# A change to a kernel

A Trainium2 kernel in raw Bass. Each change is traced through the code before it is run; then its result is given, and at the end why.

## The inputs

From the reference program:

~~~python
kernel_name = 'mk_sandwich_d1_jaxref_r4_e679bc'
_drawn_inputs = setup_inputs
def setup_inputs(seed: int=0):
    np.random.seed(seed)
    _w = jnp.asarray
    def _L0_attn_setup():
        import jax, jax.numpy as jnp
        import numpy as np
        HIDDEN = 512
        N_HEADS = 16
        HEAD_DIM = HIDDEN // N_HEADS
        BATCH = 2
        SEQ = 512
        key = jax.random.key(seed)
        ks = jax.random.split(key, 9)
        std = HIDDEN ** (-0.5)
        inp = {'hidden_states': jax.random.normal(ks[0], (BATCH, SEQ, HIDDEN), dtype=jnp.float32), 'q_w': jax.random.normal(ks[1], (HIDDEN, HIDDEN), dtype=jnp.float32) * std, 'k_w': jax.random.normal(ks[2], (HIDDEN, HIDDEN), dtype=jnp.float32) * std, 'v_w': jax.random.normal(ks[3], (HIDDEN, HIDDEN), dtype=jnp.float32) * std, 'o_w': jax.random.normal(ks[4], (HIDDEN, HIDDEN), dtype=jnp.float32) * std, 'q_b': jnp.zeros((HIDDEN,), dtype=jnp.float32), 'k_b': jnp.zeros((HIDDEN,), dtype=jnp.float32), 'v_b': jnp.zeros((HIDDEN,), dtype=jnp.float32), 'o_b': jnp.zeros((HIDDEN,), dtype=jnp.float32)}
        return inp
    _L0_attn_in = _L0_attn_setup()
    def _L0_ffn_setup():
        import jax, jax.numpy as jnp
        import numpy as np
        HIDDEN = 512
        INTER = 2048
        BATCH, LOCAL_SEQ = (2, 1024)
        key = jax.random.key(seed)
        k1, k2, k3 = jax.random.split(key, 3)
        h_shard = jax.random.normal(k1, (BATCH, LOCAL_SEQ, HIDDEN), dtype=jnp.float32)
        w_gate_up = jax.random.normal(k2, (2 * INTER, HIDDEN), dtype=jnp.float32) * 0.02
        w_down = jax.random.normal(k3, (HIDDEN, INTER), dtype=jnp.float32) * 0.02
        return {'h_shard': h_shard, 'w_gate_up': w_gate_up, 'w_down': w_down}
    _L0_ffn_in = _L0_ffn_setup()
    _d = {'L0_attn_hidden_states': _L0_attn_in['hidden_states'], 'L0_attn_q_w': _L0_attn_in['q_w'], 'L0_attn_k_w': _L0_attn_in['k_w'], 'L0_attn_v_w': _L0_attn_in['v_w'], 'L0_attn_o_w': _L0_attn_in['o_w'], 'L0_attn_q_b': _L0_attn_in['q_b'], 'L0_attn_k_b': _L0_attn_in['k_b'], 'L0_attn_v_b': _L0_attn_in['v_b'], 'L0_attn_o_b': _L0_attn_in['o_b'], 'L0_ffn_w_gate_up': _L0_ffn_in['w_gate_up'], 'L0_ffn_w_down': _L0_ffn_in['w_down']}
    _x0 = _d['L0_attn_hidden_states']
    _d['L0_attn_hidden_states'] = jax.random.normal(jax.random.fold_in(jax.random.key(seed), 1), (2, 1024, 512), dtype=_x0.dtype)
    del _x0
    return _d
def setup_inputs(seed=0):
    import zlib
    import numpy as np
    out = dict(_drawn_inputs(seed))
    spreads = {'L0_attn_q_b': (0.0, 0.1),
     'L0_attn_k_b': (0.0, 0.1),
     'L0_attn_v_b': (0.0, 0.1),
     'L0_attn_o_b': (0.0, 0.1)}
    factors = {}
    for name, (base, spread) in spreads.items():
        noise = np.random.default_rng([zlib.crc32(name.encode()), seed]).standard_normal(out[name].shape)
        drawn = base * np.exp(spread * noise) if base else spread * noise
        out[name] = jnp.asarray(drawn.astype(out[name].dtype))
    for name, factor in factors.items():
        out[name] = (out[name] * factor).astype(out[name].dtype)
    return out
~~~

## The kernel

This version passes the check below. Parts that the changes do not touch are left out, as marked.

~~~python
import concourse.bass as bass
from concourse import mybir
from contextlib import ExitStack
import numpy as np
F32 = mybir.dt.float32
F32R = mybir.dt.float32r
BF16 = mybir.dt.bfloat16
ALU = mybir.AluOpType
ACT = mybir.ActivationFunctionType
AX = mybir.AxisListType
P = 128
BATCH, SEQ, HID = 2, 1024, 512
HEADS, HD = 16, 32
INTER = 2048
KT = HID // P
TT = SEQ // P
CH = 512
NCH = SEQ // CH
UNITS = HEADS // 2
QK_ROWS = 3 * HD
ROWS = QK_ROWS + 2
SCALE = float(1.0 / np.sqrt(np.float32(HD)))
MASKED = -1.0e30
EPS = 1e-5
RING = 4
X_SLOTS = 4
FIRST_CHUNKS = (5, 6)
DMA = 16
CHUNKS = INTER // P
BLK = 512
BLOCKS = BATCH * SEQ // BLK
BT = BLK // P
GU = 2 * P
STEPS = [(c, kt, max(0, kt * P - c * CH)) for c in range(NCH) for kt in range((c + 1) * CH // P)]
NST = len(STEPS)
CHUNK_END = [max(j for j, s in enumerate(STEPS) if s[0] == c) for c in range(NCH)]
MAXES = [(h, t, 1) for h in range(2) for t in range(TT // 2)] + [(h, t, 2) for h in range(2) for t in range(TT // 2, TT)]
MAX_OFF = [sum(m[2] for m in MAXES[:n]) for n in range(len(MAXES))]
BANKS_MAX = sum(m[2] for m in MAXES)
EARLY = TT
PROJECT_STEP = max(j for j, st in enumerate(STEPS) if st[0] == 0 or st[1] < TT // 2) - 1
DONE = (2, 4, 6, 8, 9, 10, 11, 13, 15, 16, 16, 16)
BEFORE = DONE[PROJECT_STEP]
SPLIT_K = 2
STACK_DMAS = 2 * 6
ALL_UNITS = BATCH * UNITS
LAG_X = 2
AHEAD_X = 3
START = [("X", t) for t in range(AHEAD_X)]
for _t in range(AHEAD_X, TT):
    START += [("V", _t - AHEAD_X), ("X", _t)]
START += [("P", c) for c in range(NCH)]
for _t in range(TT):
    START += [("V", TT - AHEAD_X + _t)] if _t < AHEAD_X else []
    START += [("X", TT + _t)]
USE_P0 = START.index(("P", 0))
PER_UNIT = BANKS_MAX + NCH + 2 * NCH
OFF_PROJ = (MAX_OFF[BEFORE], PER_UNIT - 2)
AHEAD_V = 3
LAG_T = 2
MID = [("V", t) for t in range(AHEAD_V)]
END = []
for _t in range(TT + LAG_T):
    for _seq in (MID, END):
        if _t < TT:
            _seq.append(("O", _t))
        if _seq is MID and _t + AHEAD_V < TT:
            _seq.append(("V", _t + AHEAD_V))
        if _t >= LAG_T:
            _seq.append(("T", _t - LAG_T))
assert (2 * PER_UNIT) % RING == 0
def use_body(g):
    return len(START) + (g + 1) * PER_UNIT + (len(MID) if g >= UNITS else 0) - (2 * NCH if g == ALL_UNITS - 1 else 0)
USE_MID = use_body(UNITS - 1) + PER_UNIT
USE_END = use_body(ALL_UNITS - 1)
USES = USE_END + len(END)
def use_of_xt(e):
    return START.index(("X", e))
def use_of(kind, b, t):
    if kind == "V" and b == 0:
        return START.index(("V", t))
    if kind == "V" or b == 0:
        return USE_MID + MID.index((kind, t))
    return USE_END + END.index((kind, t))
def norm_no(b, t, second):
    n = (2 * TT - 1 if t == TT - 1 else 2 * t + 2) if second else (0 if t == 0 else 2 * t - 1)
    return BATCH * TT + b * 2 * TT + n
NORMS = 3 * BATCH * TT
def at(const, per, i):
    return const if i is None else i * per + const
def build(nc, x, qk_w, v_w, o_w, v_b, o_b, gu_w, dn_w, x1_dram, out):
    ctx = ExitStack()
    with ctx:
        def sb(stack, name, shape, dt=F32):
            return stack.enter_context(nc.sbuf_tensor(name, shape, dt))
        def sem(name):
            return ctx.enter_context(nc.semaphore(name))
# ... lines 98 to 116 left out
            k_stack = sb(att, "k_stack", [P, 2, 2, SEQ], F32R)
# ... lines 118 to 152 left out
        ps = ctx.enter_context(nc.psum_tensor("ps", [P, 8, CH], F32))
        ps_cols = ps.rearrange("p b c -> p (b c)")
        ST_BANK, ACC_BANK = RING, RING + 2
        G_BANK, U_BANK = 4, 6
        consts_loaded = sem("consts_loaded")
        consts_made = sem("consts_made")
# ... lines 159 to 164 left out
        vo_hi_done = sem("vo_hi_done")
        vo_split = sem("vo_split")
        qk_loaded = [sem(f"qk_loaded{s}") for s in range(2)]
        qk_split = sem("qk_split")
        pool_hi = sem("pool_hi")
        bank_full = sem("bank_full")
        bank_free = sem("bank_free")
# ... lines 172 to 207 left out
        def _(sp):
            sp.dma_start(v_bias[:, :], v_b.partition_broadcast(P)).then_inc(consts_loaded, DMA)
            sp.dma_start(o_bias[:, :], o_b.partition_broadcast(P)).then_inc(consts_loaded, DMA)
            def load_x(n):
                before = n - X_SLOTS
                if before >= 4 * TT:
                    sp.wait_ge(out_ready, before - 4 * TT + 1)
                elif before >= 2 * TT:
                    sp.wait_ge(x1_ready, before - 2 * TT + 1)
                elif before >= 0:
                    sp.wait_ge(xn_ready, before + 1)
                e = n % (2 * TT)
                src = x1_dram if n >= 4 * TT else x
                sp.dma_start(x_in[:, n % X_SLOTS, :], src[e * P:(e + 1) * P, :]).then_inc(x_loaded[n % X_SLOTS], DMA)
            def load_qk(g, i=None):
                if g >= 2:
                    sp.wait_ge(bank_free, at(use_body(g - 2) - PER_UNIT, 2 * PER_UNIT, i))
                u = g % UNITS
                src = qk_w[u] if i is None else qk_w[bass.ds(i * 2 + u, 1)].rearrange("a p n -> (a p) n")
                sp.dma_start(qk_raw[:, g % 2, :], src).then_inc(qk_loaded[g % 2], DMA)
            def load_stack(g, c, i=None):
                s = g % 2
                cols = slice(c * CH, (c + 1) * CH)
                for h in range(2):
                    q, k = slice(h * HD, (h + 1) * HD), slice((2 + h) * HD, (3 + h) * HD)
                    for stack, rows, part in ((q_stack, q, (st_hi, st_lo, st_hi)), (k_stack, k, (st_hi, st_hi, st_lo))):
                        for n, src in enumerate(part):
                            sp.dma_start(stack[n * HD:(n + 1) * HD, s, h, cols].bitcast(F32), src[rows, c, :].bitcast(F32)).then_inc(stack_loaded[s][c], DMA)
            def body(g, i=None):
                if 0 <= g < ALL_UNITS - 2:
                    load_qk(g + 2, i)
                if g + 1 < ALL_UNITS:
                    sp.wait_ge(bank_free, USE_P0 + NCH if g < 0 else at(use_body(g), 2 * PER_UNIT, i))
                    load_stack(g + 1, 1, i)
                if g + 2 < ALL_UNITS:
                    sp.wait_ge(bank_free, at(use_body(g) + OFF_PROJ[0] + 1, 2 * PER_UNIT, i))
                    load_stack(g + 2, 0, i)
            def residual(b, before):
                for t in range(X_SLOTS):
                    load_x((2 + b) * TT + t)
                before()
                for t in range(TT):
                    e = b * TT + t
                    sp.wait_ge(x1_ready, e + 1)
                    sp.dma_start(x1_dram[e * P:(e + 1) * P, :], x1[:, e % 2, :]).then_inc(x1_stored[e % 2], DMA)
                    if t + X_SLOTS < TT:
                        load_x((2 + b) * TT + t + X_SLOTS)
            for n in range(X_SLOTS):
                load_x(n)
                if n == 1:
                    sp.dma_start(vo_raw[:, 0], v_w).then_inc(vo_loaded[0], DMA)
                    load_qk(0)
                    load_qk(1)
            sp.dma_start(vo_raw[:, 1], o_w).then_inc(vo_loaded[1], DMA)
            for n in range(X_SLOTS, TT + X_SLOTS):
                load_x(n)
            sp.wait_ge(vo_split, 1)
            sp.wait_ge(bank_free, USE_P0 + 1)
            load_stack(0, 0)
            for n in range(TT + X_SLOTS, 2 * TT):
                load_x(n)
            sp.wait_ge(vo_split, 2)
            body(-1)
            for b in range(BATCH):
                with sp.Fori(0, UNITS // 2 - 1) as i:
                    for s in range(2):
                        body(b * UNITS + s, i)
                body(b * UNITS + UNITS - 2)
                body(b * UNITS + UNITS - 1)
                if b + 1 < BATCH:
                    residual(b, lambda: None)
            def load_w(n, c, i=None):
# ... lines 280 to 282 left out
                if n >= 2:
                    sp.wait_ge(gu_split, at(n - 1, 2, i))
                sp.dma_start(gu_raw[:, s], gu).then_inc(gu_loaded[s], DMA)
                if n >= 2:
                    sp.wait_ge(dn_split, at(n - 1, 2, i))
                sp.dma_start(dn_raw[:, s], dn).then_inc(dn_loaded[s], DMA)
            def first_weights():
                sp.wait_ge(p_used, NST * ALL_UNITS)
                load_w(0, 0)
                load_w(1, 1)
            residual(BATCH - 1, first_weights)
            for s in range(2):
                sp.wait_ge(x1_stored[s], DMA * BATCH * TT // 2)
            def finish(blk):
                for t in range(BT):
                    load_x(2 * BATCH * TT + blk * BT + t)
                for t in range(BT):
                    e = blk * BT + t
                    sp.wait_ge(out_ready, e + 1)
                    sp.dma_start(out[e * P:(e + 1) * P, :], out_t[:, e % 2, :]).then_inc(out_stored[e % 2], DMA)
            for blk in range(BLOCKS):
                n0 = blk * CHUNKS
# ... lines 305 to 312 left out
            for s in range(2):
                sp.wait_ge(out_stored[s], DMA * BLOCKS * BT // 2)
        @block.gpsimd
        def _(pool):
            nc.gpsimd.memset(ident[:, :], 0.0).then_inc(pool_hi, 1)
            nc.gpsimd.memset(mask_q[:, :], 0.0).then_inc(pool_hi, 1)
            nc.gpsimd.memset(mask_k[:, :], 0.0).then_inc(pool_hi, 1)
            nc.gpsimd.memset(ones[:, :], 1.0).then_inc(pool_hi, 1)
            nc.gpsimd.memset(eps[:, :], EPS).then_inc(pool_hi, 1)
            nc.gpsimd.memset(m_cols[:, :, :, :].bitcast(F32), 0.0).then_inc(pool_hi, 1)
            pool.wait_ge(pool_hi, 6)
            nc.gpsimd.memset(k_stack[QK_ROWS:ROWS, :, :, :].bitcast(F32), 1.0).then_inc(pool_hi, 1)
            pool.wait_ge(pool_hi, 7)
            nc.gpsimd.affine_select(out=ident[:, :], in_=ident[:, :], compare_op=ALU.not_equal, fill=1.0,
                                    base=0, pattern=[[-1, P]], channel_multiplier=1).then_inc(pool_hi, 1)
            nc.gpsimd.affine_select(out=mask_q[:, :], in_=mask_q[:, :], compare_op=ALU.is_ge, fill=MASKED,
                                    base=0, pattern=[[-1, P]], channel_multiplier=1).then_inc(pool_hi, 1)
            nc.gpsimd.affine_select(out=mask_k[:, :], in_=mask_k[:, :], compare_op=ALU.is_ge, fill=MASKED,
                                    base=0, pattern=[[1, P]], channel_multiplier=-1).then_inc(pool_hi, 1)
            pool.wait_ge(pool_hi, 10)
            nc.gpsimd.tensor_copy(ident_bf[:, :], ident[:, :]).then_inc(consts_made, 1)
            made = [10]
            def split(hi, lo, raw, done):
                nc.gpsimd.tensor_copy(hi, raw).then_inc(pool_hi, 1)
                made[0] += 1
                pool.wait_ge(pool_hi, made[0])
                nc.gpsimd.tensor_tensor(lo, raw, hi.bitcast(F32), ALU.subtract).then_inc(done, 1)
            def qk_rest(g, i=None):
                pool.wait_ge(qk_hi_done, at(g + 1, 2, i))
                nc.gpsimd.tensor_tensor(qk_lo[:, g % 2], qk_raw[:, g % 2, 0:KT * P], qk_hi[:, g % 2].bitcast(F32),
                                        ALU.subtract).then_inc(qk_split, 1)
            def pair_values(g, i=None):
                if g >= 2:
                    pool.wait_ge(p_used, at(NST * (g - 1), 2 * NST, i))
                u = g % UNITS
                cols = bass.ds(i * (4 * HD) + u * 2 * HD, 2 * HD) if i is not None else slice(u * 2 * HD, (u + 1) * 2 * HD)
                nc.gpsimd.tensor_copy(v_pair[:, g % 2], v[:, :, cols]).then_inc(v_paired, 1)
            def gu_rest(n, i=None):
                s = n % 2
                pool.wait_ge(gu_hi_done, at(n + 1, 2, i))
                nc.gpsimd.tensor_tensor(gu_lo[:, s], gu_raw[:, s], gu_hi[:, s].bitcast(F32), ALU.subtract).then_inc(gu_split, 1)
            def dn_rest(n, i=None):
                s = n % 2
                pool.wait_ge(dn_hi_done, at(n + 1, 2, i))
                nc.gpsimd.tensor_tensor(dn_lo[:, s], dn_raw[:, s], dn_hi[:, s].bitcast(F32), ALU.subtract).then_inc(dn_split, 1)
            for n, (hi, lo) in enumerate(((vw_hi, vw_lo), (ow_hi, ow_lo))):
                pool.wait_ge(vo_hi_done, n + 1)
                nc.gpsimd.tensor_tensor(lo[:, :, :], vo_raw[:, n], hi[:, :, :].bitcast(F32), ALU.subtract).then_inc(vo_split, 1)
                if n == 0:
                    qk_rest(0)
                    qk_rest(1)
            for b in range(BATCH):
                g0 = b * UNITS
                if b == 0:
                    pool.wait_ge(bank_free, use_of("V", b, TT - 1) + 1)
                    pair_values(g0)
                with pool.Fori(0, UNITS // 2 - 1) as i:
# ... lines 370 to 372 left out
                for u in (UNITS - 2, UNITS - 1):
                    if b + 1 < BATCH:
                        qk_rest(g0 + u + 2)
                    if u == UNITS - 2:
                        pair_values(g0 + UNITS - 1)
                pool.wait_ge(bank_full, use_body(g0 + UNITS - 3) + PER_UNIT)
                for k in range(KT - 1):
                    pool.wait_ge(normalised, NCH * (g0 + 2 * k + 2))
                    split(xt_hi[:, b, k, :], xt_lo[:, b, k, :], attn[:, k, :], attn_split)
                for t in range(TT):
                    e = b * TT + t
                    n = 2 * TT + e
                    pool.wait_ge(x_loaded[n % X_SLOTS], DMA * (n // X_SLOTS + 1))
                    pool.wait_ge(y_ready, e + 1)
                    if e >= 2:
# ... lines 388 to 402 left out
        def _(act):
            def root(n, slot, tiles=1):
                act.wait_ge(var_ready, n + 1 if tiles == 1 else NORMS + tiles * (n + 1 - NORMS))
                nc.scalar.activation(std[:, slot:slot + tiles], mv[:, slot:slot + tiles, 1], ACT.Sqrt, bias=eps[:, :]).then_inc(std_ready, 1)
            def hi_of_xt(b, t, use):
                act.wait_ge(bank_full, use + 1)
                nc.scalar.activation(xt_hi[:, b, :, t * P:(t + 1) * P], ps[:, use % RING].rearrange("p (k c) -> p k c", k=KT),
                                     ACT.Copy).then_inc(xt_hi_ready, 1)
            def hi_of_proj(g, c, use, i=None):
                act.wait_ge(bank_full, at(use + 1, 2 * PER_UNIT, i))
                if g >= 1:
                    act.wait_ge(stack_loaded[(g - 1) % 2][c], at(DMA * STACK_DMAS * ((g - 1) // 2 + 1), DMA * STACK_DMAS, i))
                nc.scalar.activation(st_hi[:, c, :], ps[:, use % RING], ACT.Identity, bias=qk_raw[:, g % 2, KT * P:]).then_inc(st_hi_ready, 1)
            def hi_of_vo(n, hi):
                act.wait_ge(vo_loaded[n], DMA)
                nc.scalar.activation(hi[:, :, :], vo_raw[:, n], ACT.Copy).then_inc(vo_hi_done, 1)
            def hi_of_qk(g, i=None):
                s = g % 2
                act.wait_ge(qk_loaded[s], at(DMA * (g // 2 + 1), DMA, i))
                nc.scalar.activation(qk_hi[:, s].rearrange("p k n -> p (k n)"), qk_raw[:, s, 0:KT * P], ACT.Copy).then_inc(qk_hi_done, 1)
            def exps(g, j, i=None):
                c, kt, off = STEPS[j]
                for h in range(2):
                    act.wait_ge(score_full, at(2 * NST * g + 2 * j + h + 1, 4 * NST, i))
                    if g * NST + j >= 2 and h == 0:
                        act.wait_ge(p_used, at(NST * g + j - 1, 2 * NST, i))
                    nc.scalar.activation(probs[:, j % 2, h, 0:CH - off], ps[:, ST_BANK + h, 0:CH - off], ACT.Exp,
                                         scale=SCALE).then_inc(p_ready, 1)
            def copy_acc(g, c, i=None):
                act.wait_ge(p_used, at(NST * g + CHUNK_END[c] + 1, 2 * NST, i))
                if g and c == 0:
                    act.wait_ge(normalised, at(NCH * g, 2 * NCH, i))
                rows = slice(c * 2 * HD, (c + 1) * 2 * HD)
                nc.scalar.activation(outs[rows, :], ps[0:2 * HD, ACC_BANK + c], ACT.Copy).then_inc(acc_read, 1)
                nc.scalar.activation(sums[rows, :], ps[2 * HD:4 * HD, ACC_BANK + c], ACT.Copy).then_inc(acc_read, 1)
            def hi_of_attn(b, c):
                g = (b + 1) * UNITS - 1
                act.wait_ge(bank_full, use_body(g - 2) + PER_UNIT)
                act.wait_ge(normalised, NCH * g + c + 1)
                cols = slice(c * CH, (c + 1) * CH)
                nc.scalar.activation(xt_hi[:, b, KT - 1, cols], attn[:, KT - 1, cols], ACT.Copy).then_inc(attn_hi_ready, 1)
            def max_rows(g, use, i=None):
                for c in range(NCH):
                    act.wait_ge(bank_full, at(use + c + 1, 2 * PER_UNIT, i))
                    nc.scalar.activation(q_stack[QK_ROWS:ROWS, g % 2, 0, c * CH:(c + 1) * CH], ps[0:2, (use + c) % RING], ACT.Copy).then_inc(m_rows0, 1)
            def body(g, i=None):
                use = use_body(g)
                projected = g + 2 < ALL_UNITS
                for j in range(NST if g >= 0 else 0):
                    exps(g, j, i)
                    if projected and j == 1:
                        hi_of_qk(g + 2, i)
                    if projected and j == PROJECT_STEP + 1:
                        hi_of_proj(g + 2, 0, use + OFF_PROJ[0], i)
                    if g == ALL_UNITS - 1 and j == PROJECT_STEP:
                        copy_acc(g, 0, i)
                    if g == ALL_UNITS - 1 and j == NST - 2:
                        hi_of_attn(g // UNITS, 0)
                if projected and g < 0:
                    hi_of_proj(g + 2, 0, use + OFF_PROJ[0], i)
                if 0 <= g < ALL_UNITS - 1:
                    copy_acc(g, 0, i)
                if g >= 0:
                    copy_acc(g, 1, i)
                if g + 1 < ALL_UNITS:
                    max_rows(g + 1, use + BANKS_MAX + (2 if projected else 0), i)
                if projected:
                    hi_of_proj(g + 2, 1, use + OFF_PROJ[1], i)
            def residual(b, extra):
                for t in range(TT + LAG_T):
                    if t < TT:
                        root(norm_no(b, t, False), 0)
                    if 1 <= t <= TT:
                        root(norm_no(b, t - 1, True), 1)
                    if t >= LAG_T:
                        hi_of_xt(b, t - LAG_T, use_of("T", b, t - LAG_T))
                    extra(t)
            act.wait_ge(consts_loaded, 2 * DMA)
            act.wait_ge(consts_made, 1)
            for e in range(2 * TT + LAG_X):
                if e < 2 * TT:
                    root(e, e % 2)
                if e >= LAG_X:
                    d = e - LAG_X
                    hi_of_xt(d // TT, d % TT, use_of_xt(d))
                    if d == TT - 1:
                        for c in range(NCH):
                            hi_of_proj(0, c, USE_P0 + c)
                if e == 3:
                    hi_of_vo(0, vw_hi)
                elif e in (4, 5):
                    hi_of_qk(e - 4)
                elif e == 6:
                    hi_of_vo(1, ow_hi)
            body(-1)
            def silus(n, i=None):
                s = n % 2
                act.wait_ge(gu_full, at(2 * n + 1, 4, i))
                if n >= 2:
                    act.wait_ge(h_ready, at(n - 1, 2, i))
                nc.scalar.activation(silu[:, s, :], ps[:, G_BANK + s], ACT.Silu).then_inc(silu_ready, 1)
            def hi_of_gu(n, i=None):
                s = n % 2
                act.wait_ge(gu_loaded[s], at(DMA * (n // 2 + 1), DMA, i))
                if n >= 2:
                    act.wait_ge(gu_full, at(2 * n - 2, 4, i))
                nc.scalar.activation(gu_hi[:, s], gu_raw[:, s], ACT.Copy).then_inc(gu_hi_done, 1)
            def hi_of_dn(n, i=None):
                s = n % 2
                act.wait_ge(dn_loaded[s], at(DMA * (n // 2 + 1), DMA, i))
                if n >= 2:
                    act.wait_ge(down_done, at(n - 1, 2, i))
                nc.scalar.activation(dn_hi[:, s], dn_raw[:, s], ACT.Copy).then_inc(dn_hi_done, 1)
            def first_weights(t):
                if t in (2, 4):
                    hi_of_gu(t // 2 - 1)
                elif t == 5:
                    hi_of_dn(0)
# ... lines 521 to 551 left out
        def _(vec):
            n_dve = [0]
            def step(ins):
                n_dve[0] += 1
                ins.then_inc(dve, 1)
                vec.wait_ge(dve, n_dve[0])
            def moments(src, slot):
                step(nc.vector.bn_stats(stats[:, slot, :], src))
                nc.vector.bn_aggr(mv[:, slot, :], stats[:, slot, :]).then_inc(var_ready, 1)
            def normed(dst, src, n, slot):
                vec.wait_ge(std_ready, n + 1)
                step(nc.vector.reciprocal(rstd[:, slot:slot + 1], std[:, slot:slot + 1]))
                return nc.vector.tensor_scalar(dst, src, mv[:, slot, 0:1], rstd[:, slot:slot + 1], ALU.subtract, ALU.mult)
            tiles_lo = [0]
            def lo_of_xt(b, t, use):
                tiles_lo[0] += 1
                vec.wait_ge(xt_hi_ready, tiles_lo[0])
                cols = slice(t * P, (t + 1) * P)
                nc.vector.tensor_tensor(xt_lo[:, b, :, cols], ps[:, use % RING].rearrange("p (k c) -> p k c", k=KT),
                                        xt_hi[:, b, :, cols].bitcast(F32), ALU.subtract).then_inc(bank_free, 1)
            def lo_of_proj(g, c, use, i=None, banks=2):
                vec.wait_ge(st_hi_ready, at(NCH * g + c + 1, 2 * NCH, i))
                nc.vector.scalar_tensor_tensor(st_lo[:, c, :], ps[:, use % RING], qk_raw[:, g % 2, KT * P:], st_hi[:, c, :].bitcast(F32),
                                               ALU.add, ALU.subtract).then_inc(bank_free, banks)
            def values(b, t):
                use = use_of("V", b, t)
                vec.wait_ge(bank_full, use + 1)
                if b and t == 0:
                    vec.wait_ge(v_paired, b * UNITS)
                nc.vector.tensor_tensor(v[:, t, :], ps[:, use % RING], v_bias[:, :], ALU.add).then_inc(bank_free, 1)
            def maxima(tiles, use, i=None):
                for n in tiles:
                    h, t, banks = MAXES[n]
                    first = use + MAX_OFF[n]
                    vec.wait_ge(bank_full, at(first + banks, 2 * PER_UNIT, i))
                    scores = ps_cols[:, first % RING * CH:first % RING * CH + (t + 1) * P]
                    nc.vector.reduce_max(m_full[:, t, h:h + 1], scores, AX.X).then_inc(bank_free, banks)
            def negated(g, use, i=None):
                vec.wait_ge(bank_free, at(use, 2 * PER_UNIT, i))
                nc.vector.tensor_scalar(m_cols[:, :, 0:2, 0], m_full[:, :, :], -1.0, None, ALU.mult).then_inc(dve_unit, 1)
                vec.wait_ge(dve_unit, at(g + 1, 2, i))
                nc.vector.scalar_tensor_tensor(m_cols[:, :, 0:2, 1], m_full[:, :, :], -1.0, m_cols[:, :, 0:2, 0].bitcast(F32),
                                               ALU.mult, ALU.subtract).then_inc(m_ready, 1)
            def max_rows(g, use, i=None):
                for c in range(NCH):
                    vec.wait_ge(bank_full, at(use + c + 1, 2 * PER_UNIT, i))
                    vec.wait_ge(m_rows0, at(NCH * g + c + 1, 2 * NCH, i))
                    nc.vector.tensor_copy(q_stack[QK_ROWS:ROWS, g % 2, 1, c * CH:(c + 1) * CH], ps[HD:HD + 2, (use + c) % RING]).then_inc(bank_free, 1)
            def normalise(g, i=None):
                vec.wait_ge(acc_read, at(2 * NCH * (g + 1), 4 * NCH, i))
                nc.vector.reciprocal(sums[:, :], sums[:, :]).then_inc(inverted, 1)
                vec.wait_ge(inverted, at(g + 1, 2, i))
                rows = slice((g % 2) * 2 * HD, (g % 2 + 1) * 2 * HD)
                k = g % UNITS // 2
                for c in range(NCH):
                    part = slice(c * 2 * HD, (c + 1) * 2 * HD)
                    dst = attn[rows, k, c * CH:(c + 1) * CH] if i is None else \
                        attn[rows, bass.ds(i + k, 1), c * CH:(c + 1) * CH].rearrange("p a c -> p (a c)")
                    nc.vector.tensor_tensor(dst, outs[part, :], sums[part, :], ALU.mult).then_inc(normalised, 1)
            def normalise_last(g, c):
                vec.wait_ge(acc_read, 2 * (NCH * g + c + 1))
                part, cols = slice(c * 2 * HD, (c + 1) * 2 * HD), slice(c * CH, (c + 1) * CH)
                step(nc.vector.reciprocal(sums[part, :], sums[part, :]))
                nc.vector.tensor_tensor(attn[(g % 2) * 2 * HD:(g % 2 + 1) * 2 * HD, KT - 1, cols], outs[part, :], sums[part, :], ALU.mult).then_inc(normalised, 1)
            def lo_of_attn(b, c):
                vec.wait_ge(attn_hi_ready, NCH * b + c + 1)
                cols = slice(c * CH, (c + 1) * CH)
                nc.vector.tensor_tensor(xt_lo[:, b, KT - 1, cols], attn[:, KT - 1, cols], xt_hi[:, b, KT - 1, cols].bitcast(F32),
                                        ALU.subtract).then_inc(attn_last_split, 1)
            def body(g, i=None, before=True):
                use = use_body(g)
                projected = g + 2 < ALL_UNITS
                maxima(range(EARLY), use, i)
                if before:
                    normalise(g - 1, i)
                maxima(range(EARLY, BEFORE), use, i)
                if projected:
                    lo_of_proj(g + 2, 0, use + OFF_PROJ[0], i)
                late = use + (2 if projected else 0)
                maxima(range(BEFORE, len(MAXES)), late, i)
                negated(g + 1, late + BANKS_MAX, i)
                max_rows(g + 1, late + BANKS_MAX, i)
                if projected:
                    lo_of_proj(g + 2, 1, use + OFF_PROJ[1], i)
            def residual(b):
                for t in range(AHEAD_V if b + 1 < BATCH else 0):
                    values(b + 1, t)
                for t in range(TT + LAG_T):
                    if t < TT:
                        use, e = use_of("O", b, t), b * TT + t
                        vec.wait_ge(bank_full, use + 1)
                        nc.vector.tensor_tensor(y[:, e % 2, :], ps[:, use % RING], o_bias[:, :], ALU.add).then_inc(bank_free, 1)
                        if b + 1 < BATCH and t + AHEAD_V < TT:
                            values(b + 1, t + AHEAD_V)
                        vec.wait_ge(bank_free, use + 1)
                        moments(y[:, e % 2, :], 0)
                    if 1 <= t <= TT:
                        e1 = b * TT + t - 1
                        vec.wait_ge(x1_ready, e1 + 1)
                        moments(x1[:, e1 % 2, :], 1)
                    if t < TT:
                        normed(y[:, e % 2, :], y[:, e % 2, :], norm_no(b, t, False), 0).then_inc(y_ready, 1)
                    if 1 <= t <= TT:
                        normed(xn[:, e1 % 2, :], x1[:, e1 % 2, :], norm_no(b, t - 1, True), 1).then_inc(xn_ready, 1)
                    if t >= LAG_T:
                        lo_of_xt(b, t - LAG_T, use_of("T", b, t - LAG_T))
            vec.wait_ge(consts_loaded, 2 * DMA)
            n = 0
            for e in range(2 * TT + LAG_X):
                if e < 2 * TT:
                    vec.wait_ge(x_loaded[e % X_SLOTS], DMA * (e // X_SLOTS + 1))
                    moments(x_in[:, e % X_SLOTS, :], e % 2)
                if 1 <= e <= 2 * TT:
                    d = e - 1
                    normed(xn[:, d % 2, :], x_in[:, d % X_SLOTS, :], d, d % 2).then_inc(xn_ready, 1)
                while e >= LAG_X and n < len(START):
                    kind, t = START[n]
                    n += 1
                    if kind == "X":
                        lo_of_xt(t // TT, t % TT, use_of_xt(t))
                        break
                    if kind == "V":
                        values(0, t)
                    else:
                        lo_of_proj(0, t, USE_P0 + t, banks=1)
            body(-1, before=False)
            for b in range(BATCH):
                g0 = b * UNITS
                if b:
                    vec.wait_ge(attn_split, (KT - 1) * b)
                body(g0, before=False)
                turns = UNITS // 2 - 1 - b
                with vec.Fori(0, turns) as i:
                    for s in range(2):
# ... lines 686 to 737 left out
        def _(pe):
            def three(dst, hi, lo, r_hi, r_lo, start, stop):
                nc.tensor.matmul(dst, hi, r_hi, start=start, stop=False)
                nc.tensor.matmul(dst, hi, r_lo, start=False, stop=False)
                return nc.tensor.matmul(dst, lo, r_hi, start=False, stop=stop)
            def ring(use, i=None):
                if use >= RING:
                    pe.wait_ge(bank_free, at(use - RING + 1, 2 * PER_UNIT, i))
                return ps[:, use % RING]
# ... lines 747 to 752 left out
            def tokens_by_weights(b, t, hi, lo, use):
                bank = ring(use)
                cols = slice(t * P, (t + 1) * P)
                for k in range(KT):
                    last = three(bank, xt_hi[:, b, k, cols], xt_lo[:, b, k, cols], hi[:, k, :], lo[:, k, :], k == 0, k == KT - 1)
                last.then_inc(bank_full, 1)
            def project(g, b, c, use, i=None, ks=range(KT), banks=2):
                s = g % 2
                if c == 0:
                    pe.wait_ge(qk_split, at(g + 1, 2, i))
                bank = ring(use, i) if ks[0] == 0 else ps[:, use % RING]
                cols = slice(c * CH, (c + 1) * CH)
                for k in ks:
                    last = three(bank, qk_hi[:, s, k, :], qk_lo[:, s, k, :], xt_hi[:, b, k, cols], xt_lo[:, b, k, cols],
                                 k == 0, k == KT - 1)
                if ks[-1] == KT - 1:
                    last.then_inc(bank_full, banks)
            def first_pass(g, n, use, i=None):
                s = g % 2
                if n in (0, EARLY):
                    pe.wait_ge(stack_loaded[s][0 if n == 0 else 1], at(DMA * STACK_DMAS * (g // 2 + 1), DMA * STACK_DMAS, i))
                h, t, banks = MAXES[n]
                ring(use + banks - 1, i)
                for half in range(banks):
                    bank = ps[:, (use + half) % RING]
                    width = min(CH, (t + 1) * P - half * CH)
                    diagonal = half == banks - 1
                    last = nc.tensor.matmul(bank[:, 0:width], q_stack[0:QK_ROWS, s, h, t * P:(t + 1) * P],
                                            k_stack[0:QK_ROWS, s, h, half * CH:half * CH + width], start=True, stop=not diagonal)
                    if diagonal:
                        last = nc.tensor.matmul(bank[:, width - P:width], ident_bf[:, :], mask_q[:, :], start=False, stop=True)
                last.then_inc(bank_full, banks)
            def transpose_maxima(g, use, i=None):
                pe.wait_ge(m_ready, at(g + 1, 2, i))
                for c in range(NCH):
                    bank = ring(use + c, i)
                    for t in range(CH // P):
                        cols = m_cols[:, c * CH // P + t].rearrange("p h n -> p (h n)").bitcast(F32)
                        last = nc.tensor.transpose(bank[:, t * P:(t + 1) * P], cols, ident[:, :])
                    last.then_inc(bank_full, 1)
            def scores(g, j, i=None):
                s = g % 2
                c, kt, off = STEPS[j]
                if kt == 0:
                    pe.wait_ge(bank_free, at(use_body(g) - NCH - (0 if g == ALL_UNITS - 1 else 2) + c + 1, 2 * PER_UNIT, i))
                diagonal = kt * P >= c * CH
                n = 2 * (NST * g + j)
                for h in range(2):
                    if n + h >= 2:
                        pe.wait_ge(p_ready, at(n + h - 1, 4 * NST, i))
                    bank = ps[:, ST_BANK + h]
                    last = nc.tensor.matmul(bank[:, 0:CH - off], k_stack[0:ROWS, s, h, kt * P:(kt + 1) * P],
                                            q_stack[0:ROWS, s, h, c * CH + off:(c + 1) * CH], start=True, stop=not diagonal)
                    if diagonal:
                        last = nc.tensor.matmul(bank[:, 0:P], ident_bf[:, :], mask_k[:, :], start=False, stop=True)
                    last.then_inc(score_full, 1)
            def values(g, j, i=None):
                s = g % 2
                c, kt, off = STEPS[j]
                if kt == 0 and g >= 1:
                    pe.wait_ge(acc_read, at(2 * (NCH * (g - 1) + c + 1), 4 * NCH, i))
                pe.wait_ge(p_ready, at(2 * (NST * g + j) + 2, 4 * NST, i))
                for n in range(4):
                    lhs = v_pair[:, s, kt, n * HD:(n + 1) * HD] if n < 2 else ones[:, :]
                    last = nc.tensor.matmul(ps[n * HD:(n + 1) * HD, ACC_BANK + c, off:CH], lhs, probs[:, j % 2, n % 2, 0:CH - off],
                                            start=kt == 0, stop=j == CHUNK_END[c])
                last.then_inc(p_used, 1)
            def body(g, i=None):
                use = use_body(g)
                ahead, projected = g + 1 < ALL_UNITS, g + 2 < ALL_UNITS
                batch = (g + 2) // UNITS
                if g >= 0:
                    pe.wait_ge(v_paired, at(g + 1, 2, i))
                    scores(g, 0, i)
                late = 0
                n = 0
                for j in range(NST):
                    if g >= 0 and 0 < j < NST - 1:
                        scores(g, j + 1, i)
                    while ahead and n < DONE[j]:
                        first_pass(g + 1, n, use + late + MAX_OFF[n], i)
                        n += 1
                    if projected and j == PROJECT_STEP:
                        project(g + 2, batch, 0, use + OFF_PROJ[0], i)
                        late = 2
                    if g >= 0 and j == 0:
                        scores(g, 1, i)
                    if g >= 0:
                        values(g, j, i)
                if projected:
                    project(g + 2, batch, 1, use + OFF_PROJ[1], i, range(0, SPLIT_K))
                if ahead:
                    transpose_maxima(g + 1, use + late + BANKS_MAX, i)
                if projected:
                    project(g + 2, batch, 1, use + OFF_PROJ[1], i, range(SPLIT_K, KT))
            def residual(b, order, extra):
                for n, (kind, t) in enumerate(order):
                    if kind == "V":
                        tokens_by_weights(b + 1, t, vw_hi, vw_lo, use_of("V", b + 1, t))
                    elif kind == "O":
                        if t == 0:
                            pe.wait_ge(attn_split, (KT - 1) * (b + 1))
                        if t % (TT // NCH) == 0:
                            pe.wait_ge(attn_last_split, NCH * b + t // (TT // NCH) + 1)
                        tokens_by_weights(b, t, ow_hi, ow_lo, use_of("O", b, t))
                    else:
                        transpose_x(2 * TT + b * TT + t, use_of("T", b, t))
                    extra(kind, t)
            def gate_and_up(blk, n, i=None):
                s = n % 2
                b, cols = blk * BLK // SEQ, slice(blk * BLK % SEQ, blk * BLK % SEQ + BLK)
                pe.wait_ge(gu_split, at(n + 1, 2, i))
                if n >= 2:
                    pe.wait_ge(h_ready, at(n - 1, 2, i))
                for part, bank in enumerate((G_BANK, U_BANK)):
                    for k in range(KT):
# ... lines 869 to 871 left out
            def down(blk, n, first, final, i=None):
                s = n % 2
                pe.wait_ge(h_ready, at(n + 1, 2, i))
                pe.wait_ge(dn_split, at(n + 1, 2, i))
                for t in range(BT):
                    if first and blk:
                        pe.wait_ge(acc_out, BT * (blk - 1) + t + 1)
                    cols = slice(t * P, (t + 1) * P)
                    last = three(ps[:, t], h_hi[:, s, cols], h_lo[:, s, cols], dn_hi[:, s], dn_lo[:, s], first, final)
                last.then_inc(down_done, 1)
            def first_chunks(kind, t):
                if kind == "T" and t in FIRST_CHUNKS:
                    if t == FIRST_CHUNKS[0]:
                        pe.wait_ge(acc_read, 2 * NCH * ALL_UNITS)
                    gate_and_up(0, FIRST_CHUNKS.index(t))
            pe.wait_ge(consts_made, 1)
            for kind, t in START:
                if kind == "X":
                    transpose_x(t, use_of_xt(t))
                elif kind == "V":
                    if t == 0:
                        pe.wait_ge(vo_split, 1)
                    pe.wait_ge(bank_free, use_of_xt(t) + 1)
                    tokens_by_weights(0, t, vw_hi, vw_lo, use_of("V", 0, t))
                else:
                    pe.wait_ge(bank_free, use_of_xt(TT - 1) + 1)
                    project(0, 0, t, USE_P0 + t, banks=1)
            body(-1)
            pe.wait_ge(vo_split, 2)
            for b in range(BATCH):
                g0 = b * UNITS
                with pe.Fori(0, UNITS // 2 - 1) as i:
                    for s in range(2):
                        body(g0 + s, i)
                body(g0 + UNITS - 2)
                body(g0 + UNITS - 1)
                if b + 1 < BATCH:
                    residual(b, MID, lambda kind, t: None)
                else:
                    residual(b, END, first_chunks)
            pe.wait_ge(bank_free, USES)
            for blk in range(BLOCKS):
                n0 = blk * CHUNKS
# ... lines 915 to 924 left out
def kernel(**inputs):
# ... lines 926 to 947 left out
    args = [nc.dram_tensor(k, v.shape, _mybir.dt.from_np(v.dtype), kind="ExternalInput").ap() for k, v in arrays.items()]
    x1 = nc.dram_tensor("x1_dram", (BATCH * SEQ, HID), _mybir.dt.float32, kind="Internal").ap()
    out = nc.dram_tensor("out", (BATCH * SEQ, HID), _mybir.dt.float32, kind="ExternalOutput").ap()
# ... lines 951 to 954 left out
~~~

## The check

Each version is built for the chip and then run in the instruction-level simulator with its race detector on. The run must end, and the outputs must be finite and agree with the reference within bounds. A version can fail by a data race, a semaphore race, a deadlock, NaN or inf, wrong values, a read of memory that it has not written, or a refusal by the build. The simulator fills memory that was never written with NaN and refuses most reads of bytes that still belong to an earlier tile. The race detector takes semaphore waits and drains, with what follows from them, as order. Queue order serves between TensorE's matmuls and transposes, except in the row-tile case below; on another engine it does not order a compute instruction's write after an earlier compute instruction's read, whatever the distance. It also counts as data races, when nothing orders them, two engines on one PSUM bank and 32-partition quadrant, reads included; two matmuls from different row tiles of one tiling mode into one bank and quadrant; and two Pool instructions in which different Q7 cores both read or both write the same 16 partitions, the cores being counted from each operand's start partition. A wait on an engine's compute instruction covers its earlier compute instructions. Most reads of SBUF or PSUM bytes last written under another tensor's name are refused, padding included.

## Change 1, to the kernel above

~~~diff
--- before.py
+++ after.py
@@ -38,24 +38,29 @@
 MAX_OFF = [sum(m[2] for m in MAXES[:n]) for n in range(len(MAXES))]
 BANKS_MAX = sum(m[2] for m in MAXES)
 EARLY = TT
-PROJECT_STEP = max(j for j, st in enumerate(STEPS) if st[0] == 0 or st[1] < TT // 2) - 1
-DONE = (2, 4, 6, 8, 9, 10, 11, 13, 15, 16, 16, 16)
+PROJECT_STEP = 6
+STAGE_STEP = max(j for j, st in enumerate(STEPS) if st[0] == 0 or st[1] < TT // 2)
+DONE = (2, 4, 6, 8, 8, 8, 9, 11, 13, 15, 16, 16)
 BEFORE = DONE[PROJECT_STEP]
+AT_NORM = 4
 SPLIT_K = 2
 STACK_DMAS = 2 * 6
 ALL_UNITS = BATCH * UNITS
 LAG_X = 2
-AHEAD_X = 3
-START = [("X", t) for t in range(AHEAD_X)]
-for _t in range(AHEAD_X, TT):
-    START += [("V", _t - AHEAD_X), ("X", _t)]
-START += [("P", c) for c in range(NCH)]
-for _t in range(TT):
-    START += [("V", TT - AHEAD_X + _t)] if _t < AHEAD_X else []
-    START += [("X", TT + _t)]
-USE_P0 = START.index(("P", 0))
+AHEAD_X = 6
+PROJECT_AFTER = {TT - 1: ((0, 0),), TT: ((0, 1),), 2 * TT - 3: ((1, 0),)}
+START, _v = [], 0
+for _t in range(2 * TT):
+    START.append(("X", _t))
+    for _p in PROJECT_AFTER.get(_t, ()):
+        START.append(("P", _p))
+        START += [("pad", _p)] * _p[0]
+    if _t >= AHEAD_X - 1 and _t not in PROJECT_AFTER and _v < TT:
+        START.append(("V", _v))
+        _v += 1
+assert _v == TT
 PER_UNIT = BANKS_MAX + NCH + 2 * NCH
-OFF_PROJ = (MAX_OFF[BEFORE], PER_UNIT - 2)
+OFF_PROJ = MAX_OFF[BEFORE]
 AHEAD_V = 3
 LAG_T = 2
 MID = [("V", t) for t in range(AHEAD_V)]
@@ -70,10 +75,15 @@
             _seq.append(("T", _t - LAG_T))
 assert (2 * PER_UNIT) % RING == 0
 def use_body(g):
-    return len(START) + (g + 1) * PER_UNIT + (len(MID) if g >= UNITS else 0) - (2 * NCH if g == ALL_UNITS - 1 else 0)
+    start = len(START) + (BANKS_MAX + 2 * NCH if g >= 0 else 0)
+    return start + max(g, 0) * PER_UNIT + (len(MID) if g >= UNITS else 0) - (2 * NCH if g == ALL_UNITS - 1 else 0)
 USE_MID = use_body(UNITS - 1) + PER_UNIT
 USE_END = use_body(ALL_UNITS - 1)
 USES = USE_END + len(END)
+def use_max_rows(g):
+    return use_body(g) + BANKS_MAX + (2 if 0 <= g < ALL_UNITS - 2 else 0)
+def use_of_p(g, c):
+    return START.index(("P", (g, c)))
 def use_of_xt(e):
     return START.index(("X", e))
 def use_of(kind, b, t):
@@ -234,13 +244,13 @@
                         for n, src in enumerate(part):
                             sp.dma_start(stack[n * HD:(n + 1) * HD, s, h, cols].bitcast(F32), src[rows, c, :].bitcast(F32)).then_inc(stack_loaded[s][c], DMA)
             def body(g, i=None):
-                if 0 <= g < ALL_UNITS - 2:
+                if g + 2 < ALL_UNITS:
                     load_qk(g + 2, i)
                 if g + 1 < ALL_UNITS:
-                    sp.wait_ge(bank_free, USE_P0 + NCH if g < 0 else at(use_body(g), 2 * PER_UNIT, i))
+                    sp.wait_ge(bank_free, at(use_body(g), 2 * PER_UNIT, i))
                     load_stack(g + 1, 1, i)
                 if g + 2 < ALL_UNITS:
-                    sp.wait_ge(bank_free, at(use_body(g) + OFF_PROJ[0] + 1, 2 * PER_UNIT, i))
+                    sp.wait_ge(bank_free, at(use_body(g) + OFF_PROJ + 1, 2 * PER_UNIT, i))
                     load_stack(g + 2, 0, i)
             def residual(b, before):
                 for t in range(X_SLOTS):
@@ -262,12 +272,15 @@
             for n in range(X_SLOTS, TT + X_SLOTS):
                 load_x(n)
             sp.wait_ge(vo_split, 1)
-            sp.wait_ge(bank_free, USE_P0 + 1)
+            sp.wait_ge(bank_free, use_of_p(0, 0) + 1)
             load_stack(0, 0)
             for n in range(TT + X_SLOTS, 2 * TT):
                 load_x(n)
+            sp.wait_ge(bank_free, use_of_p(0, 1) + 1)
+            load_stack(0, 1)
             sp.wait_ge(vo_split, 2)
-            body(-1)
+            sp.wait_ge(bank_free, use_of_p(1, 0) + 1)
+            load_stack(1, 0)
             for b in range(BATCH):
                 with sp.Fori(0, UNITS // 2 - 1) as i:
                     for s in range(2):
@@ -321,17 +334,18 @@
             nc.gpsimd.memset(eps[:, :], EPS).then_inc(pool_hi, 1)
             nc.gpsimd.memset(m_cols[:, :, :, :].bitcast(F32), 0.0).then_inc(pool_hi, 1)
             pool.wait_ge(pool_hi, 6)
-            nc.gpsimd.memset(k_stack[QK_ROWS:ROWS, :, :, :].bitcast(F32), 1.0).then_inc(pool_hi, 1)
-            pool.wait_ge(pool_hi, 7)
             nc.gpsimd.affine_select(out=ident[:, :], in_=ident[:, :], compare_op=ALU.not_equal, fill=1.0,
                                     base=0, pattern=[[-1, P]], channel_multiplier=1).then_inc(pool_hi, 1)
             nc.gpsimd.affine_select(out=mask_q[:, :], in_=mask_q[:, :], compare_op=ALU.is_ge, fill=MASKED,
                                     base=0, pattern=[[-1, P]], channel_multiplier=1).then_inc(pool_hi, 1)
             nc.gpsimd.affine_select(out=mask_k[:, :], in_=mask_k[:, :], compare_op=ALU.is_ge, fill=MASKED,
                                     base=0, pattern=[[1, P]], channel_multiplier=-1).then_inc(pool_hi, 1)
-            pool.wait_ge(pool_hi, 10)
+            pool.wait_ge(pool_hi, 9)
             nc.gpsimd.tensor_copy(ident_bf[:, :], ident[:, :]).then_inc(consts_made, 1)
-            made = [10]
+            pool.wait_ge(consts_made, 1)
+            nc.gpsimd.memset(k_stack[QK_ROWS:ROWS, :, :, :].bitcast(F32), 1.0).then_inc(consts_made, 1)
+            pool.wait_ge(consts_made, 2)
+            made = [9]
             def split(hi, lo, raw, done):
                 nc.gpsimd.tensor_copy(hi, raw).then_inc(pool_hi, 1)
                 made[0] += 1
@@ -452,22 +466,20 @@
                     exps(g, j, i)
                     if projected and j == 1:
                         hi_of_qk(g + 2, i)
-                    if projected and j == PROJECT_STEP + 1:
-                        hi_of_proj(g + 2, 0, use + OFF_PROJ[0], i)
-                    if g == ALL_UNITS - 1 and j == PROJECT_STEP:
+                    if projected and j == STAGE_STEP:
+                        hi_of_proj(g + 2, 0, use + OFF_PROJ, i)
+                    if g == ALL_UNITS - 1 and j == CHUNK_END[0] + 2:
                         copy_acc(g, 0, i)
                     if g == ALL_UNITS - 1 and j == NST - 2:
                         hi_of_attn(g // UNITS, 0)
-                if projected and g < 0:
-                    hi_of_proj(g + 2, 0, use + OFF_PROJ[0], i)
                 if 0 <= g < ALL_UNITS - 1:
                     copy_acc(g, 0, i)
                 if g >= 0:
                     copy_acc(g, 1, i)
                 if g + 1 < ALL_UNITS:
-                    max_rows(g + 1, use + BANKS_MAX + (2 if projected else 0), i)
+                    max_rows(g + 1, use_max_rows(g), i)
                 if projected:
-                    hi_of_proj(g + 2, 1, use + OFF_PROJ[1], i)
+                    hi_of_proj(g + 2, 1, use_max_rows(g) + NCH, i)
             def residual(b, extra):
                 for t in range(TT + LAG_T):
                     if t < TT:
@@ -485,9 +497,8 @@
                 if e >= LAG_X:
                     d = e - LAG_X
                     hi_of_xt(d // TT, d % TT, use_of_xt(d))
-                    if d == TT - 1:
-                        for c in range(NCH):
-                            hi_of_proj(0, c, USE_P0 + c)
+                    for g, c in PROJECT_AFTER.get(d, ()):
+                        hi_of_proj(g, c, use_of_p(g, c))
                 if e == 3:
                     hi_of_vo(0, vw_hi)
                 elif e in (4, 5):
@@ -621,18 +632,18 @@
             def body(g, i=None, before=True):
                 use = use_body(g)
                 projected = g + 2 < ALL_UNITS
-                maxima(range(EARLY), use, i)
+                maxima(range(AT_NORM), use, i)
                 if before:
                     normalise(g - 1, i)
-                maxima(range(EARLY, BEFORE), use, i)
+                maxima(range(AT_NORM, BEFORE), use, i)
+                if projected and g >= 0:
+                    lo_of_proj(g + 2, 0, use + OFF_PROJ, i)
+                late = use_max_rows(g) - BANKS_MAX
+                maxima(range(BEFORE, len(MAXES)), late, i)
+                negated(g + 1, use_max_rows(g), i)
+                max_rows(g + 1, use_max_rows(g), i)
                 if projected:
-                    lo_of_proj(g + 2, 0, use + OFF_PROJ[0], i)
-                late = use + (2 if projected else 0)
-                maxima(range(BEFORE, len(MAXES)), late, i)
-                negated(g + 1, late + BANKS_MAX, i)
-                max_rows(g + 1, late + BANKS_MAX, i)
-                if projected:
-                    lo_of_proj(g + 2, 1, use + OFF_PROJ[1], i)
+                    lo_of_proj(g + 2, 1, use_max_rows(g) + NCH, i)
             def residual(b):
                 for t in range(AHEAD_V if b + 1 < BATCH else 0):
                     values(b + 1, t)
@@ -669,11 +680,12 @@
                     n += 1
                     if kind == "X":
                         lo_of_xt(t // TT, t % TT, use_of_xt(t))
-                        break
+                        if t < 2 * TT - 1:
+                            break
                     if kind == "V":
                         values(0, t)
-                    else:
-                        lo_of_proj(0, t, USE_P0 + t, banks=1)
+                    if kind == "P":
+                        lo_of_proj(*t, use_of_p(*t), banks=1 + t[0])
             body(-1, before=False)
             for b in range(BATCH):
                 g0 = b * UNITS
@@ -832,19 +844,19 @@
                     while ahead and n < DONE[j]:
                         first_pass(g + 1, n, use + late + MAX_OFF[n], i)
                         n += 1
-                    if projected and j == PROJECT_STEP:
-                        project(g + 2, batch, 0, use + OFF_PROJ[0], i)
+                    if projected and g >= 0 and j == PROJECT_STEP:
+                        project(g + 2, batch, 0, use + OFF_PROJ, i)
                         late = 2
                     if g >= 0 and j == 0:
                         scores(g, 1, i)
                     if g >= 0:
                         values(g, j, i)
                 if projected:
-                    project(g + 2, batch, 1, use + OFF_PROJ[1], i, range(0, SPLIT_K))
+                    project(g + 2, batch, 1, use_max_rows(g) + NCH, i, range(0, SPLIT_K))
                 if ahead:
-                    transpose_maxima(g + 1, use + late + BANKS_MAX, i)
+                    transpose_maxima(g + 1, use_max_rows(g), i)
                 if projected:
-                    project(g + 2, batch, 1, use + OFF_PROJ[1], i, range(SPLIT_K, KT))
+                    project(g + 2, batch, 1, use_max_rows(g) + NCH, i, range(SPLIT_K, KT))
             def residual(b, order, extra):
                 for n, (kind, t) in enumerate(order):
                     if kind == "V":
@@ -893,9 +905,10 @@
                         pe.wait_ge(vo_split, 1)
                     pe.wait_ge(bank_free, use_of_xt(t) + 1)
                     tokens_by_weights(0, t, vw_hi, vw_lo, use_of("V", 0, t))
-                else:
+                elif kind == "P":
                     pe.wait_ge(bank_free, use_of_xt(TT - 1) + 1)
-                    project(0, 0, t, USE_P0 + t, banks=1)
+                    project(t[0], 0, t[1], use_of_p(*t), banks=1 + t[0])
+            pe.wait_ge(consts_made, 2)
             body(-1)
             pe.wait_ge(vo_split, 2)
             for b in range(BATCH):
~~~

### Trace

1. Hunks in order.
 - Constants: `PROJECT_STEP`, `STAGE_STEP`, `DONE`, `AT_NORM`, new `START` with pads, scalar `OFF_PROJ`.
 - `use_body`, `use_max_rows`, `use_of_p`: numbering of the PSUM ring uses.
 - SP: `body(-1)` goes; `load_stack(0,1)` and `load_stack(1,0)` move into the prologue.
 - Pool: the `k_stack` memset moves behind `ident_bf` and counts on `consts_made`.
 - ACT: the place of `hi_of_proj` and of the last unit's `copy_acc`.
 - DVE: `normalise` after 4 maxima, renumbered projections, a changed `START` loop.
 - PE: no chunk-0 projection in `body(-1)`; a wait for `consts_made` 2.

2. Constants. `STEPS` has j 0..3 for c=0 and 4..11 for c=1, so NST=12 and CHUNK_END=[3,11]. `MAXES` has 8 one-bank entries, then 8 two-bank entries; offsets are 0..7, 8, 10, ..., 22, and BANKS_MAX=24. PER_UNIT=30, and 60 % 4 = 0. The old PROJECT_STEP was 7-1=6, so it is unchanged, and STAGE_STEP=7 equals the old PROJECT_STEP+1. BEFORE=DONE[6]=9, and OFF_PROJ=MAX_OFF[9]=10.

3. `START` by hand: X0-4 at 0-4; X5 5, V0 6; X6 7, V1 8; X7 9, P(0,0) 10; X8 11, P(0,1) 12; X9 13, V2 14; X10 15, V3 16; X11 17, V4 18; X12 19, V5 20; X13 21, P(1,0) 22, pad 23; X14 24, V6 25; X15 26, V7 27. The length is 28 and `_v` ends at 8, so the assert holds.

4. Do the use numbers close up? use_body(-1)=28. Unit 0's first pass takes 28..51, the max rows 52 and 53 (use_max_rows(-1)=52), and project(1,·,1) 54 and 55. use_body(0)=28+28=56. In body(0) entries 0..8 take 56..65, the chunk-0 projection 66 and 67, entries 9..15 take 68..81, the max rows 82 and 83, chunk 1 takes 84 and 85; use_body(1)=86. Body(14) has no projection and takes 26, matching the `- 2 * NCH` for unit 15.

5. Does a two-bank maximum straddle the ring end? Body(-1): 28+8=36, bank 0. Body(0): n=8 at 64, bank 0; n=9 at 68, bank 0. Body(1): 94, bank 2. All bases and offsets stay even, MID adds 24, and so `first % RING` is 0 or 2.

6. Does DVE follow PE's order? One X ends each trip: e=2 X0, ..., e=7 X5, e=8 V0 X6, e=9 V1 X7, e=10 P(0,0) X8, e=11 P(0,1) X9, e=15 V5 X13, e=16 P(1,0) pad X14, e=17 V6 X15, then V7 because `if t < 2 * TT - 1` skips the break. The pad matches no branch; its count comes from `banks=1 + t[0]` on both sides: bank_full and bank_free both go from 22 to 24. V6 then waits for bank_full 26, which PE reaches after X14 (25) and V6 (26).

7. Can the prologue deadlock? SP stops at bank_free >= 11 with x tiles 0..11 issued. DVE reaches P(0,0) at e=10, needing only tile 10. PE's project needs bank_free 10 (X7, at DVE e=9) and qk_split 1; ACT issues `hi_of_qk(0)` at e=4. ACT does `hi_of_proj(0,0)` after hi_of_xt(7) in e=9, and root(9) precedes it, so DVE's normed(9) is served. Tile 12 is loaded after load_stack(0,0) and needed at e=12. Tile 15 waits for xn_ready 12, set at DVE e=12. P(0,1) raises bank_free to 13 at e=11. For P(1,0), ring(22) needs 19 and V4 gives that at e=14; root(15) comes before ACT's wait. No cycle remains.

8. Is xn rewritten too early? normed(10) at e=11 writes slot 0 after lo_of_xt(8) at e=10, which waits xt_hi_ready behind ACT's bank_full wait for X8. One X per trip keeps this order.

9. Does P(1,0) overwrite staging still being copied? `hi_of_proj(1,0)` waits `stack_loaded[0][0]` at 192, twelve DMAs of 16. The Trainium skill's DMA page says only the full increment means all data has landed; 192 is the total of all twelve. load_stack(0,0) is issued after bank_free 11, long before, and DVE's lo follows st_hi_ready 3. The order of st_hi_ready is (0,0), (0,1), (1,0), (1,1), matching `NCH * g + c + 1`. In body(-1), `hi_of_proj(1,1)` waits `stack_loaded[0][1]` 192, given by load_stack(0,1). Unit 2's chunk 0 waits `stack_loaded[1][0]`, given by load_stack(1,0). The removed SP `body(-1)` issued exactly those two loads, so nothing is lost.

10. Loads in SP's body(0): bank_free 56 is lo_of_proj(1,1) done (54, 55). Next 67: before the projection the count is 66, after it 68, so 67 is reachable only through lo_of_proj(2,0). Does load_stack(2,0) overwrite unit 0's chunk-0 columns under its scores? `hi_of_proj` comes after exps(0,7), whose score_full covers every step with kt < 4 or c=0. That closes.

11. `load_qk(2)` waits 26; unit 0's last projection ended at 13. `load_qk(3)` waits use_body(1)-30=56, where unit 1's chunk 1 ends. qk_hi slot 0 is rewritten after qk_loaded[0] 32, behind `load_qk(2)`'s wait for 26.

12. Pool: pool_hi has 6 memsets and 3 selects, 9, and `made = [9]` continues from it. Could the memset of partitions 96-97 collide with another Pool write on other cores? `pool.wait_ge(consts_made, 1)` stands before and `wait_ge(consts_made, 2)` after it. The skill's GPSIMD page warns that consecutive Pool instructions are no barrier between cores; these waits supply it. k_stack's rows 96-97 are first read in scores of body(0), after PE's `consts_made` 2. The two increments are ordered, so ACT's and PE's waits for 1 stay tied to the first.

13. Does `normalise(g-1)` after four maxima block PE? At n=8 PE needs bank_free use+5, hence normalise. It needs acc_read from copy_acc(g-1,1), which needs only p_used of body(g-1), already issued. ACT reaches that copy before exps(g,0). No cycle.

14. Does body(0)'s chunk-0 projection reach DVE in place? PE emits n=8, then project, then n=9 with late=2; DVE runs maxima up to 9, lo_of_proj, then `late = use_max_rows(g) - BANKS_MAX` = use+2. For body(-1) DVE skips lo_of_proj with `g >= 0` and late is 28, as use + late is on PE.

15. Unit 15: copy_acc(15,0) now follows exps j=5 and waits p_used 184, step 3's values, and normalised 30. Step 3 needs only probabilities already made. PE then writes ACC_BANK+1, a different bank from the one read. normalise(14)'s place on DVE is in left-out lines; its needs, acc_read of unit 14, come earlier on ACT.

16. m_full's rewrite: body(0)'s maxima wait bank_full 57, which PE posts after its m_ready wait in transpose_maxima(0). The write is behind negated's reads.

17. Weighing: numbering, staging and waits agree in every trip tried. transpose_x and parts of the DVE and Pool loops are left out and carry no visible change. The riskiest new access is P(1,0) rewriting st_hi chunk 0 in the prologue, closed by `act.wait_ge(stack_loaded[(g - 1) % 2][c], ...)` at 192. The forecast is that the version passes.

Verdict before the run: it passes the check (chance of passing: 90 in 100).

### Result

The version passed the check.

## Why change 1 passed

A near version failed with a data race:

~~~text
RaceCondition: Serialization hazard (Pool instruction with Q7 core 0 writing SBUF partitions 96-111 then Pool instruction with Q7 core 6 writing SBUF partitions 96-111): the earlier instruction is Pool instruction #16 and engine Pool is only synchronized with Pool instructions through #15 when the current instruction issues; two Q7 cores both reading, or both writing, the same 16 SBUF partitions at the same time can corrupt data and hang the Pool engine (seen on trn2 hardware). Make the Pool engine wait for the earlier instruction's completion before it issues the current one.
Earlier instruction:
[cut]
~~~

From that version to this one:

~~~diff
--- before.py
+++ after.py
@@ -345,4 +345,5 @@
             pool.wait_ge(consts_made, 1)
             nc.gpsimd.memset(k_stack[QK_ROWS:ROWS, :, :, :].bitcast(F32), 1.0).then_inc(consts_made, 1)
+            pool.wait_ge(consts_made, 2)
             made = [9]
             def split(hi, lo, raw, done):
~~~

The change moves the `k_stack[QK_ROWS:ROWS, ...]` memset from between two `pool_hi` waits to the end of the constants. QK_ROWS is 96, and the check counts Q7 cores from the operand's start partition, so core 0 writes partitions 96-97. A 128-partition Pool write has core 6 on 96-111.

The next Pool compute instruction is the `vw_lo` subtraction, a full-width write. Its wait, `pool.wait_ge(vo_hi_done, n + 1)`, does not cover the memset: ACT starts on `consts_made` 1, which `ident_bf` supplies before the memset. The line that keeps the order is `pool.wait_ge(consts_made, 2)`.

The near version lacks only that line. Its message reports core 0, then core 6, writing 96-111, with Pool synchronised only through #15. The earlier one is the memset: of the Pool writes printed up to there only it starts at partition 96, and the one line that differs is the wait for it. The later one is likely the `vw_lo` subtraction, the next Pool compute instruction; the operands are cut from the message. In the old kernel `pool.wait_ge(pool_hi, 7)` did this work. On the other side, `pool.wait_ge(consts_made, 1)` separates the `ident_bf` copy from the memset.

The deciding rule, no two Q7 cores writing the same 16 partitions unordered, comes from the message. The GPSIMD page adds that consecutive Pool instructions are no barrier. The ring renumbering also closes: 28 prologue uses, then unit starts at 56 and 86.

On a chip. No chip run of this version is shown, and a pass in the simulator leaves that open.

The trace in hindsight. The forecast was right. Step 12 decided the Pool risk: it asked whether the memset meets other cores and closed it with the waits on both sides, the later one being the line the near version lacks. Step 17 nevertheless ranked the `P(1,0)` staging rewrite as riskiest.

Step 13 is false where it says "at n=8 PE needs bank_free use+5": that entry calls `ring` for offset 9, which needs use+6. Four maxima give only use+4, so its conclusion stands.

Step 15 rested on left-out DVE lines for the place of `normalise(14)`; the pass shows no deadlock there in the simulator.

To carry over. When a Pool write whose operand starts at a partition other than 0 is moved, check for a Pool completion wait between it and the full-width Pool writes on both sides. A wait on another engine's semaphore serves only if that engine's own waits before the increment, with what follows from them, cover the moved instruction.
